# A change to a kernel

A Trainium2 kernel in Tile for eight cores. Each change is traced through the code before it is run; then its result is given, and at the end why.

## The reference

~~~python
import numpy as np
import jax
import jax.numpy as jnp
def _softmax(x, axis=-1):
    return jax.nn.softmax(x, axis=axis)
def _gelu(x):
    return jax.nn.gelu(x, approximate=True)
def _silu(x):
    return jax.nn.silu(x)
def _sigmoid(x):
    return jax.nn.sigmoid(x)
def _layernorm(x, axis=-1, eps=1e-05):
    m = jnp.mean(x, axis=axis, keepdims=True)
    v = jnp.var(x, axis=axis, keepdims=True)
    return (x - m) / jnp.sqrt(v + eps)
def _scatter_add(tgt, idx, src, axis=0):
    return tgt.at[idx].add(src)
def _segment_sum(src, seg, n):
    return jax.ops.segment_sum(src, seg, n)
kernel_name = 'mk_rec_standalone_d1_rec_r8_61f274'
def setup_float32(seed: int=0):
    np.random.seed(seed)
    _w = jnp.asarray
    def _rec_inputs():
        import jax
        import jax.numpy as jnp
        _rk = jax.random.key(0)
        r_x_emb = -0.000849101 + 1.0004 * jax.random.normal(jax.random.fold_in(_rk, 1), (512, 39, 16), jnp.float32)
        return r_x_emb
    r_x_emb = _rec_inputs()
    def _L0_rec_setup():
        import jax, jax.numpy as jnp
        import numpy as np
        NUM_FIELD = 39
        CIN_SIZE = [128, 128]
        EMBED_DIM = 16
        BATCH = 256
        key = jax.random.key(0)
        k1, k2, k3 = jax.random.split(key, 3)
        x_emb = jax.random.normal(k1, (BATCH, NUM_FIELD, EMBED_DIM), dtype=jnp.float32)
        W0 = jax.random.normal(k2, (CIN_SIZE[0], NUM_FIELD * NUM_FIELD), dtype=jnp.float32) * 0.02
        W1 = jax.random.normal(k3, (CIN_SIZE[1], CIN_SIZE[0] * NUM_FIELD), dtype=jnp.float32) * 0.02
        return {'x_emb': x_emb, 'W0': W0, 'W1': W1}
    _L0_rec_all = _L0_rec_setup()
    _L0_rec_in = {k: v for k, v in _L0_rec_all.items() if k in ('W0', 'W1')}
    del _L0_rec_all
    return {'r_x_emb': r_x_emb, 'L0_rec_W0': _L0_rec_in['W0'], 'L0_rec_W1': _L0_rec_in['W1']}
def reference_float32(r_x_emb, L0_rec_W0, L0_rec_W1):
    import jax
    import jax.numpy as jnp
    def _L0_rec_ref(x_emb, W0, W1):
        import jax, jax.numpy as jnp
        import numpy as np
        NUM_FIELD = 39
        CIN_SIZE = [128, 128]
        EMBED_DIM = 16
        BATCH = 256
        B, F, D = x_emb.shape
        x = x_emb
        outs = []
        for W in (W0, W1):
            last = x.shape[1]
            inter = (x[:, :, None, :] * x_emb[:, None, :, :]).reshape(B, last * F, D)
            x = jnp.einsum('bid,hi->bhd', inter, W)
            outs.append(x.sum(axis=-1))
        return jnp.concatenate(outs, axis=-1)
    y = _L0_rec_ref(r_x_emb, L0_rec_W0, L0_rec_W1)
    return y
_drawn_inputs = setup_float32
def setup_float32(seed=0):
    import zlib
    import numpy as np
    out = dict(_drawn_inputs(seed))
    spreads = {}
    factors = {}
    for name, (base, spread) in spreads.items():
        noise = np.random.default_rng([zlib.crc32(name.encode()), seed]).standard_normal(out[name].shape)
        drawn = base * np.exp(spread * noise) if base else spread * noise
        out[name] = jnp.asarray(drawn.astype(out[name].dtype))
    for name, factor in factors.items():
        out[name] = (out[name] * factor).astype(out[name].dtype)
    return out
def setup_inputs():
    return {k: jnp.asarray(v).astype(jnp.bfloat16) for k, v in setup_float32(0).items()}
def reference(**inputs):
    out = reference_float32(**{k: v.astype(jnp.float32) for k, v in inputs.items()})
    return jax.tree.map(lambda v: v.astype(jnp.bfloat16), out)
~~~

## The kernel

This version passes the check below.

~~~python
import ml_dtypes
import numpy as np
import concourse.bass as bass
from concourse import mybir
M8 = ("core_a", "core_b", "hbm")
F, D, H, BL = 39, 16, 128, 64
NT = 7
def input_shard_spec():
    return {"r_x_emb": (M8, None, None), "L0_rec_W1": (M8, None)}
T_SQ = (1, 2, 3, 4)
CC, CW = 272, 65
def _const_table():
    p = np.arange(128)
    mask = [
        np.repeat(((p[:, None] // D) % n == np.arange(n)[None, :]).astype(np.float32), 40, axis=1) for n in (4, 2)
    ]
    mask.append((p[:, None] % 32 == np.arange(32)[None, :]).astype(np.float32))
    corr = np.zeros((128, len(T_SQ), CW), np.float32)
    for k, t in enumerate(T_SQ):
        for r in range(117):
            i, sh = r % F, 3 * t + r // F
            corr[r, k, i] -= 0.5
            corr[r, k, (i + sh) % F] -= 0.5
    return np.concatenate(mask + [corr.reshape(128, -1)], axis=1).astype(ml_dtypes.bfloat16)
def kernel(tc, ins, outs):
    nc = tc.nc
    bf, f32 = mybir.dt.bfloat16, mybir.dt.float32
    mult, add = mybir.AluOpType.mult, mybir.AluOpType.add
    ACTF = mybir.ActivationFunctionType
    ET = mybir.EngineType
    x, w0, w1 = ins["r_x_emb"], ins["L0_rec_W0"], ins["L0_rec_W1"]
    out = outs[0]
    tab_np = _const_table()
    NCT = tab_np.shape[1]
    table = nc.inline_tensor(tab_np, name="ctable")
    with (
        tc.sbuf_pool(name="sb", bufs=1) as sb,
        tc.psum_pool(name="pacc", bufs=2) as pacc,
        tc.psum_pool(name="pb", bufs=5) as pb,
        tc.psum_pool(name="pm", bufs=1) as pm,
    ):
        xT = sb.tile([117, 512], bf, name="xT")
        A = [sb.tile([128, 512], bf, name=f"A{h}") for h in range(2)]
        Bd = {t: sb.tile([117, 512], bf, name=f"Bd{t}") for t in (5, 6)}
        selF = sb.tile([117, 3 * F], bf, name="selF")
        ct = sb.tile([128, NCT], bf, name="ct")
        w0f = sb.tile([128, 58 * F], bf, name="w0f")
        w0T = sb.tile([117, NT, H], bf, name="w0T")
        w1s = sb.tile([128, 16 * F], bf, name="w1s")
        w1a = sb.tile([128, 8, 16 * F], bf, name="w1a")
        P = sb.tile([117, NT, BL * D], bf, name="P")
        xg = sb.tile([128, 8, 40], bf, name="xg")
        Xb2 = sb.tile([128, 4, 2, 40], bf, name="Xb2")
        Xb4 = sb.tile([128, 4, 4, 40], bf, name="Xb4")
        x1T = sb.tile([128, 8, H], bf, name="x1T")
        Gs = sb.tile([128, 40, BL], bf, name="Gs")
        opart = [sb.tile([128, H], bf, name=f"opart{k}") for k in range(2)]
        ob = [sb.tile([32, 2 * H], bf, name=f"ob{k}") for k in range(2)]
        oall = [sb.tile([32, 8, 2 * H], bf, name=f"oall{k}") for k in range(2)]
        warm = sb.tile([128, 512], bf, name="warm")
        cyc = sb.tile([128, 58], bf, name="cyc")
        selB = sb.tile([128, 20, F], bf, name="selB")
        selS = sb.tile([128, 12, F], bf, name="selS")
        selA = sb.tile([117, 4, F], bf, name="selA")
        idt = sb.tile([128, 128], bf, name="idt")
        we2 = sb.tile([128, 19, 37], bf, name="we2")
        Dw = sb.tile([128, 20, F], bf, name="Dw")
        ident = idt[:]
        def free_ap(base, dims):
            return bass.AP(base.tensor, base.offset, [list(base.ap[0])] + dims)
        def sel(lo, hi, t):
            if t in T_SQ:
                return selS[lo:hi, 3 * t - 3 : 3 * t, :].rearrange("p r i -> p (r i)")
            n = 2 if t == 6 else 3
            return selB[lo:hi, 3 * t : 3 * t + n, :].rearrange("p r i -> p (r i)")
        ROWS = {0: (0, 64), 1: (64, 117), None: (0, 117)}
        xv = x[:, :, :].rearrange("b i d -> i b d")
        nc.sync.dma_start(out=xT[78:117, :].rearrange("i (b d) -> i b d", d=D), in_=xv[:, 0:32, :])
        nc.sync.dma_start(out=w0f[:, 0 : F * F], in_=w0[:, :])
        for r in range(3):
            nc.sync.dma_start(
                out=A[1][r * F : r * F + F, :].rearrange("i (b d) -> i b d", d=D), in_=xv[:, 32:64, :]
            )
        nc.sync.dma_start(out=ct[:], in_=table[:, :])
        nc.sync.dma_start(
            out=w1s[:].rearrange("i (h j) -> i h j", j=F),
            in_=w1[:, :].rearrange("h (i j) -> i h j", j=F),
        )
        for r in range(2):
            nc.sync.dma_start(out=Bd[6][r * F : r * F + F, :], in_=A[1][18 + r : 18 + r + F, :])
        with tc.manual_schedule(engines={ET.PE, ET.Activation, ET.DVE, ET.Pool}):
            nc.gpsimd.memset(cyc[:], 0.0)
            for lo, hi, k in ((0, F, 0), (0, F, -39), (64, 117, 14), (64, 117, -25)):
                nc.gpsimd.affine_select(
                    out=cyc[lo:hi, :], in_=cyc[lo:hi, :], compare_op=mybir.AluOpType.not_equal, fill=1.0,
                    base=k, pattern=[[1, 58]], channel_multiplier=-1,
                )
            nc.gpsimd.memset(cyc[64:78, :], 0.0)
            nc.gpsimd.memset(idt[:], 0.0)
            nc.gpsimd.affine_select(
                out=idt[:], in_=idt[:], compare_op=mybir.AluOpType.not_equal, fill=1.0,
                base=0, pattern=[[1, 128]], channel_multiplier=-1,
            )
            nc.vector.memset(warm[:], 0.0)
            nc.vector.memset(xT[0:78, :], 0.0)
            nc.vector.memset(xg[:, :, F : F + 1], 1.0)
            nc.vector.tensor_copy(selA[:], free_ap(cyc[0:117, :], [[0, 4], [1, F]]))
            nc.vector.tensor_tensor(
                selS[:], free_ap(cyc[:, 3:], [[1, 12], [1, F]]), free_ap(cyc[:, :], [[0, 12], [1, F]]), op=add
            )
            nc.vector.tensor_copy(selB[:], free_ap(cyc[:, :], [[1, 20], [1, F]]))
            nc.vector.memset(selF[0:64, :], 0.0)
            nc.vector.tensor_copy(selF[64:117, :], selS[64:117, 9:12, :].rearrange("p r i -> p (r i)"))
            with tc.collective(
                replica_groups=[list(range(8))], shared_outs=[w1a[:], oall[0][:], oall[1][:]], sems=3
            ) as cc:
                s_w1, s_o0, s_o1 = cc.sems
                pw = pm.tile([128, 512], f32, name="pw", tag="m")
                def dummy(n, cols=128):
                    for _ in range(n):
                        nc.tensor.matmul(pw[:, 0:cols], warm[:, 0:128], warm[:, 0:cols], start=True, stop=True)
                def mk_B(t, h, rt):
                    m = 78 if t == 6 else 117
                    ps = pb.tile([128, 512], f32, name="psB", tag="b")
                    lo, hi = ROWS[rt]
                    src = A[h] if rt is not None else xT
                    nc.tensor.matmul(ps[0:m, :], sel(lo, hi, t), src[lo:hi, :], start=True, stop=True)
                    return ps
                def prod(ps, t, h):
                    m = 78 if t == 6 else 117
                    dst = P[0:m, t, h * 512 : h * 512 + 512]
                    if t in T_SQ:
                        nc.scalar.activation(dst, ps[0:m, :], ACTF.Square, scale=0.5**0.5)
                    else:
                        nc.vector.tensor_tensor(dst, ps[0:m, :], A[h][0:m, :], op=mult)
                def mk_x1(t, h, acc, first=False, last=False, gs=range(4)):
                    m = 78 if t == 6 else 117
                    n = 4 // len(acc)
                    for g in gs:
                        nc.tensor.matmul(
                            acc[g // n][:, (g % n) * H : (g % n) * H + H],
                            P[0:m, t, h * 512 + g * 128 : h * 512 + g * 128 + 128],
                            w0T[0:m, t, :],
                            start=(first and g % n == 0),
                            stop=last,
                            skip_group_check=True,
                        )
                def mk_xg():
                    ps = pm.tile([128, 512], f32, name="psx", tag="m")
                    for g in range(8):
                        nc.tensor.matmul(
                            ps[:, g * F : g * F + F], A[g // 4][0:F, (g % 4) * 128 : (g % 4) * 128 + 128],
                            idt[0:F, 0:F], start=True, stop=True,
                        )
                    nc.scalar.copy(xg[:, :, 0:F], ps[:, 0 : 8 * F].rearrange("p (g j) -> p g j", j=F))
                def mk_Xbd(h):
                    src = xg[:, 4 * h : 4 * h + 4, :]
                    dst, c0, n = (Xb2, 160, 2) if h == 0 else (Xb4, 0, 4)
                    nc.gpsimd.tensor_tensor(
                        dst[:],
                        free_ap(src, [[40, 4], [0, n], [1, 40]]),
                        free_ap(ct[:, c0:], [[0, 4], [40, n], [1, 40]]),
                        op=mult,
                    )
                def mk_G(gs, Xb, n, pools=(pb,) * 4):
                    nr, w = 8 // n, 16 * n
                    pss = [
                        pl.tile([128, 512], f32, name="psG", tag="b" if pl is pb else "m") for pl in pools[:nr]
                    ]
                    for k, g in enumerate(gs):
                        for rt in range(nr):
                            rows = slice(w * rt, w * rt + w)
                            nc.tensor.matmul(
                                pss[rt][:, k * 40 * n : (k + 1) * 40 * n],
                                x1T[rows, g, :],
                                Xb[rows, g % 4, :, :].rearrange("p b j -> p (b j)"),
                                start=True,
                                stop=True,
                            )
                    return pss
                def ev_G(pss, gs, n):
                    nr, ng = len(pss), len(gs)
                    for rt in range(nr):
                        src = pss[rt][:, 0 : ng * n * 40].rearrange("p (g b j) -> p g b j", g=ng, j=40)
                        dst = (
                            Gs[:, :, 8 * gs[0] : 8 * gs[0] + 8 * ng]
                            .rearrange("p j (g r b) -> p g r b j", g=ng, r=nr)[:, :, rt, :, :]
                        )
                        if rt % 2 == 0:
                            nc.scalar.copy(dst, src)
                        else:
                            nc.vector.tensor_copy(dst, src)
                dummy(5, 512)
                psA = [pacc.tile([128, 512], f32, name="psA", tag="acc") for _ in range(2)]
                selA128 = selA[:].rearrange("p r i -> p (r i)")[:, 0:128]
                for q in range(2):
                    nc.tensor.matmul(
                        psA[q][:, 0:256], selA128, xT[:, q * 256 : q * 256 + 256], start=True, stop=True
                    )
                nc.scalar.copy(A[0][:, 0:256], psA[0][:, 0:256])
                nc.vector.tensor_copy(A[0][:, 256:512], psA[1][:, 0:256])
                b1 = mk_B(1, 0, None)
                b2 = mk_B(2, 0, None)
                w0v = w0f[:, 0 : F * F].rearrange("p (a b) -> p a b", a=F)
                nc.gpsimd.tensor_copy(we2[:, :, 0:18], w0v[:, 20:39, 21:39])
                nc.gpsimd.tensor_copy(Dw[:, 0, :], w0f[:, 0 : F * F : F + 1])
                prod(b1, 1, 0)
                prod(b2, 2, 0)
                nc.vector.tensor_copy(we2[:, :, 18:37], w0v[:, 20:39, 0:19])
                nc.vector.tensor_copy(
                    w0f[:, F * F :].rearrange("p (a b) -> p a b", a=19)[:, :, 20:39], w0v[:, 0:19, 20:39]
                )
                nc.vector.tensor_tensor(
                    Dw[:, 1:20, 0:20],
                    free_ap(w0f[:, 1:], [[1, 19], [40, 20]]),
                    free_ap(w0f[:, F:], [[F, 19], [40, 20]]),
                    op=add,
                )
                b0 = mk_B(0, 0, 0)
                b3 = mk_B(3, 0, 1)
                prod(b3, 3, 0)
                b5 = mk_B(5, 0, 0)
                b4 = mk_B(4, 0, 1)
                prod(b4, 4, 0)
                nc.vector.tensor_tensor(
                    Dw[:, 1:20, 20:39],
                    free_ap(we2[:, :, :].rearrange("p a b -> p (a b)"), [[1, 19], [38, 19]]),
                    free_ap(w0f[:, 800 + F :], [[F, 19], [40, 19]]),
                    op=add,
                )
                prod(b0, 0, 0)
                prod(b5, 5, 0)
                pw0 = [pacc.tile([117, 4, H], f32, name="pw0", tag="acc") for _ in range(2)]
                Dwf = Dw[:].rearrange("p s i -> p (s i)")
                for k, t in enumerate((1, 2, 3, 4, 5, 6, 0)):
                    m = 78 if t == 6 else 117
                    nc.tensor.matmul(
                        pw0[k // 4][0:m, k % 4, :], Dwf[:, 117 * t : 117 * t + m], ident,
                        start=(k % 4 == 0), stop=(t != 0), skip_group_check=True,
                    )
                b6 = mk_B(6, 0, 0)
                nc.scalar.copy(w0T[:, 1:5, :], pw0[0][:])
                nc.scalar.copy(w0T[:, 5, :], pw0[1][:, 0, :])
                nc.scalar.copy(w0T[0:78, 6, :], pw0[1][0:78, 1, :])
                mk_xg()
                for r in range(3):
                    nc.gpsimd.dma_start(out=Bd[5][r * F : r * F + F, :], in_=A[1][15 + r : 15 + r + F, :])
                prod(b6, 6, 0)
                b0 = mk_B(0, 1, 0)
                b1 = mk_B(1, 1, 1)
                prod(b0, 0, 1)
                prod(b1, 1, 1)
                b2 = mk_B(2, 1, 0)
                b3 = mk_B(3, 1, 1)
                prod(b2, 2, 1)
                mk_Xbd(0)
                cc.remote_dma_broadcast_einops(w1a[:], w1s[:], remote_sem=s_w1, repeat="R p f -> S p R f")
                cc.wait_inc(s_w1, 16, acquire=[w1a[:]])
                mk_Xbd(1)
                acc0 = [pacc.tile([128, 512], f32, name="acc0", tag="acc")]
                mk_x1(1, 0, acc0, first=True)
                mk_x1(2, 0, acc0)
                for k, t in enumerate(T_SQ):
                    nc.tensor.matmul(
                        pw0[1][0:CW, 2, :], ct[0:117, CC + CW * k : CC + CW * k + CW], w0T[:, t, :],
                        start=False, stop=(t == T_SQ[-1]), skip_group_check=True,
                    )
                nc.scalar.copy(w0T[:, 0, :], pw0[1][:, 2, :])
                prod(b3, 3, 1)
                bF = pb.tile([128, 512], f32, name="psB", tag="b")
                nc.tensor.matmul(bF[0:117, :], selF[:], A[1][0:117, :], start=True, stop=True)
                prod(Bd[6], 6, 1)
                prod(bF, 4, 1)
                prod(Bd[5], 5, 1)
                for t in (3, 4, 5, 6):
                    mk_x1(t, 0, acc0)
                mk_x1(0, 0, acc0, last=True)
                nc.scalar.copy(x1T[:, 0:4, :], acc0[0][:].rearrange("p (g h) -> p g h", g=4))
                acc1 = [
                    pacc.tile([128, 512], f32, name="acc1", tag="acc"),
                    pm.tile([128, 512], f32, name="acc2", tag="m"),
                    pacc.tile([128, 512], f32, name="acc3", tag="acc"),
                ]
                def x1_group(g):
                    for k, t in enumerate((1, 0, 2, 6, 3, 4, 5)):
                        mk_x1(t, 1, acc1, first=(k == 0), last=(k == 6), gs=(g,))
                    eng = nc.scalar.copy if g % 2 else nc.vector.tensor_copy
                    eng(x1T[:, 4 + g, :], acc1[g][:, 0:H])
                x1_group(0)
                x1_group(1)
                x1_group(2)
                acc1.append(pacc.tile([128, 512], f32, name="acc4", tag="acc"))
                gh0 = mk_G((0, 1, 2, 3), Xb2, 2)
                ev_G(gh0, (0, 1, 2, 3), 2)
                g45 = mk_G((4, 5), Xb4, 4, (pm, pb))
                x1_group(3)
                ev_G(g45, (4, 5), 4)
                ev_G(mk_G((6,), Xb4, 4), (6,), 4)
                ev_G(mk_G((7,), Xb4, 4), (7,), 4)
                wv = w1a[:].rearrange("i r (h j) -> i r h j", j=F)
                po = [
                    pacc.tile([128, 512], f32, name="po0", tag="acc"),
                    pm.tile([128, 512], f32, name="po1", tag="m"),
                ]
                pf = [pb.tile([128, 512], f32, name="pf", tag="b") for _ in range(2)]
                def mk_out(h, j):
                    c = j % 4
                    lhs = Gs[:, j, 32 * h : 32 * h + 32]
                    if j == F:
                        nc.tensor.matmul(pf[h][0:32, H : 2 * H], lhs, ident, start=True, stop=True,
                                         tile_position=(0, 0), skip_group_check=True)
                        return
                    nc.tensor.matmul(
                        po[h][32 * c : 32 * c + 32, 0:H].rearrange("p (r h) -> p r h", r=8),
                        lhs, wv[:, :, :, j], start=(j < 4), stop=(j >= F - 4),
                        tile_position=(0, 32 * c),
                    )
                def fold(h):
                    nc.tensor.matmul(pf[h][0:32, 0:H], ct[:, 240:272], opart[h][:], start=False, stop=True,
                                     tile_position=(0, 0), skip_group_check=True)
                def send(h, sem):
                    cc.remote_dma_broadcast_einops(oall[h][:], ob[h][:], remote_sem=sem, repeat="R p f -> S p R f")
                for h in range(2):
                    for j in [F] + list(range(F)):
                        mk_out(h, j)
                    nc.scalar.copy(opart[h][:], po[h][:, 0:H])
                    nc.vector.tensor_copy(ob[h][:, 0:H], pf[h][0:32, H : 2 * H])
                fold(0)
                nc.vector.tensor_copy(ob[0][:, H : 2 * H], pf[0][0:32, 0:H])
                send(0, s_o0)
                fold(1)
                nc.scalar.copy(ob[1][:, H : 2 * H], pf[1][0:32, 0:H])
                send(1, s_o1)
                cc.wait_inc(s_o0, 16, acquire=[oall[0][:]])
                cc.wait_inc(s_o1, 16, acquire=[oall[1][:]])
        ov = out[:, :].rearrange("(r k b) f -> k b r f", r=8, k=2)
        for k in range(2):
            nc.sync.dma_start(out=ov[k], in_=oall[k][:])
~~~

## The check

Each version is built for the chip and then run in the instruction-level simulator with its race detector on. The run must end, and the outputs must be finite and agree with the reference within bounds. A version can fail by a data race, a semaphore race, a deadlock, NaN or inf, wrong values, a read of memory that it has not written, or a refusal by the build. The simulator fills memory that was never written with NaN and refuses most reads of bytes that still belong to an earlier tile. Tile gives a tile its slot at its first write; tiles of one tag take their slots in the order in which the code first writes them, while other ready work may be reordered; a deadlock over slots is found when the kernel is built. The race detector takes semaphore waits and drains, with what follows from them, as order. Queue order serves between TensorE's matmuls and transposes, except in the row-tile case below; on another engine it does not order a compute instruction's write after an earlier compute instruction's read, whatever the distance. It also counts as data races, when nothing orders them, two engines on one PSUM bank and 32-partition quadrant, reads included; two matmuls from different row tiles of one tiling mode into one bank and quadrant; and two Pool instructions in which different Q7 cores both read or both write the same 16 partitions, the cores being counted from each operand's start partition. A wait on an engine's compute instruction covers its earlier compute instructions. Most reads of SBUF or PSUM bytes last written under another tensor's name are refused, padding included.

## Change 1, to the kernel above

~~~diff
--- before.py
+++ after.py
@@ -2,6 +2,7 @@
 import numpy as np
 import concourse.bass as bass
 from concourse import mybir
+from concourse.libnrt import PhysicalAddress, get_dma_mask_from_physical, logical_to_physical_core_id
 M8 = ("core_a", "core_b", "hbm")
 F, D, H, BL = 39, 16, 128, 64
 NT = 7
@@ -55,7 +56,6 @@
         x1T = sb.tile([128, 8, H], bf, name="x1T")
         Gs = sb.tile([128, 40, BL], bf, name="Gs")
         opart = [sb.tile([128, H], bf, name=f"opart{k}") for k in range(2)]
-        ob = [sb.tile([32, 2 * H], bf, name=f"ob{k}") for k in range(2)]
         oall = [sb.tile([32, 8, 2 * H], bf, name=f"oall{k}") for k in range(2)]
         warm = sb.tile([128, 512], bf, name="warm")
         cyc = sb.tile([128, 58], bf, name="cyc")
@@ -298,6 +298,7 @@
                 ev_G(mk_G((6,), Xb4, 4), (6,), 4)
                 ev_G(mk_G((7,), Xb4, 4), (7,), 4)
                 wv = w1a[:].rearrange("i r (h j) -> i r h j", j=F)
+                ob = [oall[h][:, 0, :] for h in range(2)]
                 po = [
                     pacc.tile([128, 512], f32, name="po0", tag="acc"),
                     pm.tile([128, 512], f32, name="po1", tag="m"),
@@ -318,8 +319,6 @@
                 def fold(h):
                     nc.tensor.matmul(pf[h][0:32, 0:H], ct[:, 240:272], opart[h][:], start=False, stop=True,
                                      tile_position=(0, 0), skip_group_check=True)
-                def send(h, sem):
-                    cc.remote_dma_broadcast_einops(oall[h][:], ob[h][:], remote_sem=sem, repeat="R p f -> S p R f")
                 for h in range(2):
                     for j in [F] + list(range(F)):
                         mk_out(h, j)
@@ -327,12 +326,29 @@
                     nc.vector.tensor_copy(ob[h][:, 0:H], pf[h][0:32, H : 2 * H])
                 fold(0)
                 nc.vector.tensor_copy(ob[0][:, H : 2 * H], pf[0][0:32, 0:H])
-                send(0, s_o0)
                 fold(1)
                 nc.scalar.copy(ob[1][:, H : 2 * H], pf[1][0:32, 0:H])
-                send(1, s_o1)
-                cc.wait_inc(s_o0, 16, acquire=[oall[0][:]])
-                cc.wait_inc(s_o1, 16, acquire=[oall[1][:]])
-        ov = out[:, :].rearrange("(r k b) f -> k b r f", r=8, k=2)
-        for k in range(2):
-            nc.sync.dma_start(out=ov[k], in_=oall[k][:])
+                ov = out[:, :].rearrange("(r k b) f -> k b r f", r=8, k=2)
+                for arm in tc.SwitchCoreId([ET.Pool, ET.SP]):
+                    base = arm.logical - arm.logical % 8
+                    node = arm.node_id_4
+                    def place(r):
+                        phys = logical_to_physical_core_id((base + r) % 128, node)
+                        return phys, PhysicalAddress.from_phys(phys, node_id=node)
+                    def mask(r):
+                        return get_dma_mask_from_physical(place(r)[0], place(0)[0])
+                    r = arm.logical % 8
+                    dst = place(0)[1]
+                    for h, sem in ((0, s_o0), (1, s_o1)):
+                        if r:
+                            cc.remote_dma(
+                                oall[h][:, r, :], ob[h][:], remote_sem=sem,
+                                pid=dst.pnc, routing_id=dst.rid, dma_engine_mask=mask(r),
+                            )
+                    if r == 0:
+                        for h, sem in ((0, s_o0), (1, s_o1)):
+                            cc.wait_inc(
+                                sem, sum(mask(q).bit_count() for q in range(1, 8)), acquire=[oall[h][:]]
+                            )
+                        for h in range(2):
+                            nc.sync.dma_start(out=ov[h], in_=oall[h][:])
~~~

### Trace

1. The hunks in order.
 - Import: `PhysicalAddress`, `get_dma_mask_from_physical` and `logical_to_physical_core_id`.
 - The SBUF tiles `ob0` and `ob1`, `[32, 256]` bf16, are removed.
 - `ob = [oall[h][:, 0, :] for h in range(2)]`: `ob[h]` becomes slot 0 of `oall[h]`.
 - `send`, which broadcast on `s_o0` and `s_o1`, is removed.
 - Both sends, both waits of 16 and the two output DMAs are removed. In their place is a per-core switch on Pool and SP: ranks 1 to 7 send to rank 0, and rank 0 waits and stores.
 - No PSUM tile, pool tag or matmul changes.

2. Space. Two tiles of 256 × 2 = 512 bytes per partition go away and none is added. SBUF use falls, so space raises nothing.

3. The alias. `oall[h]` is `[32, 8, 256]`, so slot 0 is columns 0 to 255 of partitions 0 to 31, and slot r starts at byte 512·r. `nc.vector.tensor_copy(ob[h][:, 0:H], pf[h][0:32, H : 2 * H])` writes bytes 0 to 255. The second copy, on VectorE for h = 0 and ScalarE for h = 1, writes bytes 256 to 511. Together they fill slot 0, all 32 partitions, under the name `oall{h}`. The `ob` list is defined before the loop that first uses it. Each operand is PSUM in and SBUF out on an engine with a PSUM port, starts at partition 0, and keeps its old shape and dtype.

4. Can a local write to slot 0 meet an arriving remote write? The destination is `oall[h][:, r, :]`, and the send sits under `if r:`, so r runs from 1 to 7. For r = 1 the bytes are 512 to 1023; for r = 4, 2048 to 2559; for r = 7, 3584 to 4095. None touches 0 to 511. The seven senders are disjoint among themselves too. On ranks 1 to 7 nothing arrives in `oall` at all, because `dst = place(0)[1]` is always rank 0. `if r:` closes the question.

5. Can a sender read its source early? `cc.remote_dma(oall[h][:, r, :], ob[h][:], ...)` reads slot 0, whose writers are the two copies of step 3, earlier in program order on tracked tiles. Tile derives that dependency and its waits. `fold(1)` and the ScalarE copy now also precede the h = 0 send; that costs overlap only.

6. PSUM around the moved lines. The VectorE copy of `pf[0]` follows `fold(0)`, while `fold(1)` writes `pf[1]`, another `pb` tile and therefore another bank. In the loop, the copy from `pf[0]` columns 128 to 255 and the later fold into columns 0 to 127 share a bank, but Tile orders accesses by two engines within one tensor. No engine pair is new here.

7. Does removing the early sends lose an order that something else used? After `send(0, s_o0)` the old code had `fold(1)` and a copy into `ob[1]`; neither reads what the send wrote. The removed waits guarded only `oall`, and their replacements sit before the new output DMAs. The Pool wait on `s_w1` stays where it was.

8. Semaphore counts. Rank 0 waits for `sum(mask(q).bit_count() for q in range(1, 8))`. Rank q passes `dma_engine_mask=mask(q)`, where `mask(r)` is `get_dma_mask_from_physical(place(r)[0], place(0)[0])`. Sender and waiter evaluate the same function on the same pair: q = 1, 4 and 7 each contribute their own mask's population, once per half. What does one engine add? The Trainium skill, in its DMA page, says each participating engine posts a strongly ordered +1 after its data. The passing broadcast agrees: 16 engines shared by eight destinations give 2 per source, and 8 × 2 = 16 is the old wait. If masks hold two bits, the new total is 14. The library's exact increment is not printed.

9. Can another increment meet that wait? `s_o0` receives only h = 0 transfers and `s_o1` only h = 1. Each wait asks for the full sum, so it passes only after every sender's last engine; a partial mixture cannot reach it. Rank 0 itself sends nothing and is not counted, since the range starts at 1. On ranks 1 to 7 both semaphores stay at zero with no wait, so nothing hangs there.

10. Could the ranks wait on each other in a circle? Ranks 1 to 7 wait for their own copies and for rank 0's buffer readiness, then send. Rank 0 waits for seven arrivals and sends nothing that they need at this point. The graph is a star into rank 0. The earlier `w1a` exchange remains symmetric outside the switch. Readiness comes from the collective's `shared_outs`, which every core enters; its implementation is not printed.

11. Addresses. `base = arm.logical - arm.logical % 8` gives the group's first core and `place(0)` its rank 0. For logical 0 to 7, base is 0 and r equals the logical id, matching `replica_groups=[list(range(8))]`. The parameter `r` of `place` and `mask` shadows the outer `r`, and the helpers are called inside their own arm, so no late-binding value leaks. `r` is assigned before the sends use it.

12. The store. On rank 0 each `cc.wait_inc(..., acquire=[oall[h][:]])` precedes `nc.sync.dma_start(out=ov[h], in_=oall[h][:])`. Slot 0 was written by VectorE and ScalarE, and slots 1 to 7 were acquired. SP is listed in `tc.SwitchCoreId([ET.Pool, ET.SP])`, so a store in an arm is permitted on its face, with Pool covering the remote traffic. The view `(r k b) f -> k b r f` gives `ov[h]` the shape `[32, 8, 256]`, row r·64 + h·32 + b, exactly as before. Both halves cover 512 rows.

13. Is anything read but unwritten? Rank 0 reads all eight slots, and all are written. Ranks 1 to 7 read only slot 0. Their `out` is no longer written. That is harmless if the result is taken from rank 0 and fatal if every core's copy is compared; the printed lines do not decide it. No line in the kernel reads `out` back.

14. X-bar hazard. The hang page of the Trainium skill warns about transposes beside remote writes. No DMA here sets a transpose, so that condition is absent.

15. Weighing. No certain fault emerges on any schedule. The riskiest new access is the local write of slot 0 inside a buffer that peers write remotely; `if r:` with destination slot r closes it, and the summed mask wait closes the read. What remains is unprinted: which cores' outputs are compared, and whether the builder accepts local writes to a shared output and an SP store inside the switch. The forecast is a pass with moderate confidence.

Verdict before the run: it passes the check (chance of passing: 66 in 100).

### Result

The version passed the check.

## Why change 1 passed

A near version read memory that it had not written, or went out of bounds:

~~~text
concourse.bass_interp.WorkerFailure: Worker process crashed during simulation: 2 (exit code 1), 3 (exit code 1), 4 (exit code 1), 5 (exit code 1), 6 (exit code 1), 7 (exit code 1), 8 (exit code 1)
Worker 2 raised RuntimeError: Attempt to read data for sbuf tensor oall0_125 (id: 25) accessed memory that's partially uninitialized
(The other workers' errors are in this exception's `raised`, and on stderr.)
~~~

From that version to this one:

~~~diff
--- before.py
+++ after.py
@@ -329,7 +329,8 @@
                 fold(1)
                 nc.scalar.copy(ob[1][:, H : 2 * H], pf[1][0:32, 0:H])
-                for arm in tc.SwitchCoreId([ET.Pool]):
+                ov = out[:, :].rearrange("(r k b) f -> k b r f", r=8, k=2)
+                for arm in tc.SwitchCoreId([ET.Pool, ET.SP]):
                     base = arm.logical - arm.logical % 8
-                    node = arm.logical // 128 if False else arm.node_id_4
+                    node = arm.node_id_4
                     def place(r):
                         phys = logical_to_physical_core_id((base + r) % 128, node)
@@ -350,5 +351,4 @@
                                 sem, sum(mask(q).bit_count() for q in range(1, 8)), acquire=[oall[h][:]]
                             )
-        ov = out[:, :].rearrange("(r k b) f -> k b r f", r=8, k=2)
-        for k in range(2):
-            nc.sync.dma_start(out=ov[k], in_=oall[k][:])
+                        for h in range(2):
+                            nc.sync.dma_start(out=ov[h], in_=oall[h][:])
~~~

The place most likely to break is the store of `oall[h][:]`, which reads all eight slots. In the passing kernel the `repeat=` broadcast filled eight slots on every core, so every core could store. After change 1 ranks 1 to 7 send `ob[h][:]` to rank 0 and fill only their own slot 0; slots 1 to 7 are filled on rank 0 alone.

The near version kept `nc.sync.dma_start(out=ov[k], in_=oall[k][:])` after the switch, so every core ran it. Workers 2 to 8 failed, seven in all, and worker 2's message names `oall0_125` as "partially uninitialized". Worker 1 is absent from the list; it is likely rank 0, the only core with all slots.

This version puts the store under `if r == 0:` and adds `ET.SP` to the switch, so that the SP queue's store lies in the arm. There `acquire=[oall[h][:]]` makes the store wait for the announced count, the same mask population that the senders were given; the declaration itself holds no engine. Slot 0 comes from the local copies, slots 1 to 7 from the peers.

The deciding rule is the check's: memory that was never written may as a rule not be read by a DMA store.

On a chip. No chip run of this version is shown, and a pass in the simulator leaves that open.

The trace in hindsight. The forecast was right. Step 13 decided it: "Rank 0 reads all eight slots, and all are written. Ranks 1 to 7 read only slot 0."

Step 7 is false in "The Pool wait on `s_w1` stays": `cc.wait_inc` there executes nothing; later readers of `w1a` wait. Step 9 is false in "On ranks 1 to 7 both semaphores stay at zero": the join pads those arms up to rank 0's total.

Step 8's increment per engine and step 10's readiness rested on unprinted code. The pass settles the doubts of steps 13 and 15: outputs left unstored on ranks 1 to 7, local writes into the shared buffer and the SP store in the switch are accepted.

To carry over. When a broadcast becomes a gather to one core, list which slots each core still receives, and check that every later read of the whole buffer runs only on the core that has them all.
